# A change to a kernel

A Trainium2 kernel in raw Bass. Each change is traced through the code before it is run; then its result is given, and at the end why.

## The inputs

From the reference program:

~~~python
kernel_name = 'mk_adaln_d2_jaxref_r8_ca90e5'
~~~

The reference program's inputs, by name, type and shape:

~~~text
L0_attn_hidden_states: float32 [8, 256, 128]
L0_attn_Wq: float32 [128, 128]
L0_attn_bq: float32 [128]
L0_attn_Wv: float32 [128, 128]
L0_attn_bv: float32 [128]
L0_attn_anomaly_matrix: float32 [128, 128]
L0_ffn_router_w: float32 [128, 8]
L0_ffn_router_b: float32 [8]
L0_ffn_sw1: float32 [128, 256]
L0_ffn_sb1: float32 [256]
L0_ffn_sw2: float32 [256, 128]
L0_ffn_sb2: float32 [128]
L0_ffn_rw1: float32 [8, 128, 256]
L0_ffn_rb1: float32 [8, 256]
L0_ffn_rw2: float32 [8, 256, 128]
L0_ffn_rb2: float32 [8, 128]
L0_c: float32 [8, 128]
L0_wmod: float32 [128, 768]
L1_attn_Wq: float32 [128, 128]
L1_attn_bq: float32 [128]
L1_attn_Wk: float32 [128, 128]
L1_attn_bk: float32 [128]
L1_attn_Wv: float32 [128, 128]
L1_attn_bv: float32 [128]
L1_attn_temperature: float32 [16, 1, 1]
L1_ffn_gate_w: float32 [8, 128]
L1_ffn_w_gate: float32 [8, 128, 176]
L1_ffn_w_up: float32 [8, 128, 176]
L1_ffn_w_down: float32 [8, 176, 128]
L1_ffn_sw_gate: float32 [128, 176]
L1_ffn_sw_up: float32 [128, 176]
L1_ffn_sw_down: float32 [176, 128]
L1_ffn_shared_gate_w: float32 [1, 128]
L1_c: float32 [8, 128]
L1_wmod: float32 [128, 768]
~~~

## The kernel

This version passes the check below. Parts that the changes do not touch are left out, as marked.

~~~python
from contextlib import ExitStack
import concourse.bass as bass
from concourse import mybir
D = 128
B, S = 8, 256
TOK = B * S
NT = TOK // D
TPB = S // D
NP = B // 2
TPP = NT // NP
PT = TOK // NP
E = 8
H0 = 256
C0 = H0 // D
H1 = 176
F1 = (E + 1) * H1
C1 = -(-F1 // D)
FP = C1 * D
HEADS, DH = 16, 8
HPG = 4
NG = B * HEADS // HPG
GPB = HEADS // HPG
GPP = NG // NP
GT = HPG * DH * 2
KVR = 4
LAG = 4
GR = 4
STEPS0 = (E + 1) * C0
EPS = 1e-5
def two_block_adaln(nc, a, out, scratch):
    fp32, fp32r = mybir.dt.float32, mybir.dt.float32r
    bf16, u32 = mybir.dt.bfloat16, mybir.dt.uint32
    ACT, ALU, AX = mybir.ActivationFunctionType, mybir.AluOpType, mybir.AxisListType
    with ExitStack() as ctx:
        def sb(name, shape, dt=fp32):
            return ctx.enter_context(nc.sbuf_tensor(name, shape, dt))
        def sem(name):
            return ctx.enter_context(nc.semaphore(name))
        X = sb("X", [128, NT, D])
        SC = sb("SC", [128, NT, D])
        AO = SC
        XT = sb("XT", [128, TOK])
        XH = sb("XH", [128, 2, PT], fp32r)
        XL = sb("XL", [128, 2, PT], fp32r)
        qT = sb("qT", [128, TOK])
        with ExitStack() as early:
            def sb_early(name, shape, dt=fp32):
                return early.enter_context(nc.sbuf_tensor(name, shape, dt))
            PR = sb_early("PR", [128, NT, S])
            PRT = sb_early("PRT", [128, B, TPB, S])
            tqT = sb_early("tqT", [128, TOK])
            V = sb_early("V", [128, NT, D])
# ... lines 53 to 55 left out
        EX = sb("EX", [128, 3, HPG, 2 * S])
        VS = sb("VS", [128, 2, GPP, S], fp32r)
        KS = sb("KS", [128, 2, GPP, S], fp32r)
        HH = tqT
        ident = sb("ident", [128, 128])
        ones = sb("ones", [128, 128])
        iota = sb("iota", [128, E])
        yT = sb("yT", [128, 2, PT])
        tmp = sb("tmp", [128, 4, PT])
        hidf = tmp[:, 2:4, :]
        hidf0 = tmp
        with ExitStack() as first:
            stage0 = first.enter_context(nc.sbuf_tensor("stage0", [128, 2 * STEPS0 * D], fp32))
        with ExitStack() as between:
            EX3 = between.enter_context(nc.sbuf_tensor("EX3", [128, HPG, 2 * S], fp32))
        hidh = sb("hidh", [128, 3, PT], fp32r)
        hidl = sb("hidl", [128, 3, PT], fp32r)
        O = sb("O", [128, 2, GPB, S])
        def ex1(g, j):
            r = (g + 1) % 4
            return EX[:, r, j, :] if r < 3 else EX3[:, j, :]
        stage1 = tmp[:, :, :].rearrange("p r n -> p (r n)")[:, 0:FP]
        b0q = sb("b0q", [128, 1])
        rw0 = sb("rw0", [128, E]); rb0 = sb("rb0", [128, E])
        ub0 = sb("ub0", [128, E + 1, C0]); sb2 = sb("sb2", [128, 1])
        db0 = sb("db0", [128, D])
        w1q = sb("w1q", [128, D]); w1vk = sb("w1vk", [128, 2 * D]); b1q = sb("b1q", [128, 1])
        b1v = sb("b1v", [128, D]); b1kt = sb("b1kt", [128, 2, D])
        temp = sb("temp", [128, 2])
        rw1 = sb("rw1", [128, E + 1])
        WH = sb("WH", [128, 3 * FP], fp32r)
        WL = sb("WL", [128, 3 * FP], fp32r)
        wmod = sb("wmod", [128, 2, 6 * D])
        act_out = wmod[:, :, :].rearrange("p l n -> p (l n)").rearrange("p (r n) -> p r n", r=3)
        cT = sb("cT", [128, 2, B]); scT = sb("scT", [128, 2, B])
        G = sb("G", [128, GR, PT])
# ... lines 92 to 102 left out
        RP = 2 * TPP
# ... lines 104 to 107 left out
        W = sb("W", [128, RP, E + 1]); res = sb("res", [128, RP, E + 1])
        WT = sb("WT", [128, 2, PT])
        kvf = sb("kvf", [128, 2, 2, D])
        b1k = kvf[:, 0, 0, :]
        kvs = sb("kvs", [128, KVR, 4, D], fp32r)
        nm1 = sb("nm1", [128, 4, HPG, 2]); Z1 = sb("Z1", [128, 4, HPG, 2])
        rz1 = sb("rz1", [128, 4, HPG, 2])
        qs4 = sb("qs4", [128, 2, HPG, 2, HPG, DH])
        P = ctx.enter_context(nc.psum_tensor("P", [128, 8, PT], fp32))
        names = ["ld_c", "ld_i", "ld_mod0", "ld_mod1", "ld_b", "ld_w0", "ld_v0", "ld_up0", "ld_down0", "ld_w1", "ld_r1", "silu_done",
# ... lines 118 to 142 left out
        def per_partition(v, n):
            return v.rearrange("(p n) -> p n", n=n)
        def tiles(p):
            return range(TPP * p, TPP * p + TPP)
        def half(p):
            return slice(TPP * (p % 2), TPP * (p % 2) + TPP)
        def summed(n):
            return min(n, NP) * STEPS0 + max(n - NP, 0) * C1
        def cols(p):
            return slice(PT * p, PT * p + PT)
        def block0(i):
            return (i + E * C0) % STEPS0
        def experts_of(n):
            i = n % C1
            rows = range(i * D, i * D + D)
            return sorted({min(r // H1, E) for r in rows})
        def gate_loads(q):
            return 1 if q < NP * E else len(experts_of(q - NP * E))
        def gates_loaded(q):
            return 16 * sum(gate_loads(m) for m in range(q % GR, q + 1, GR))
        def gates_used(q):
            return C0 * (q + 1) if q < NP * E else NP * E * C0 + q - NP * E + 1
        N_LD = {"ld_c": 3, "ld_i": 1, "ld_mod0": 1, "ld_mod1": 1, "ld_b": 7, "ld_w0": 3, "ld_v0": 2, "ld_up0": 2, "ld_down0": 2, "ld_w1": 6, "ld_r1": 2}
        @block.sync
        def _(sp):
            def load(dst, src, name):
                sp.dma_start(dst, src).then_inc(s[name], 16)
            def load_x(p):
                sp.dma_start(X[:, TPP * p:TPP * p + TPP, :],
                             a["x"].rearrange("(t p) d -> p t d", p=128)[:, TPP * p:TPP * p + TPP, :]
                             ).then_inc(ld_x[p], 16)
# ... lines 174 to 217 left out
            def load_experts_1(w):
                sp.wait_ge(s["zeroed"], w + 1)
                if w < 2:
                    routed, shared = (("L1_ffn_w_gate", "L1_ffn_sw_gate"), ("L1_ffn_w_up", "L1_ffn_sw_up"))[w]
                    sp.dma_start(stage1[:, 0:E * H1].rearrange("p (e i) -> p e i", e=E),
                                 a[routed].rearrange("e d i -> d e i")).then_inc(s["stage_loaded"], 16)
                    sp.dma_start(stage1[:, E * H1:F1], a[shared]).then_inc(s["stage_loaded"], 16)
                else:
                    n = E * H1 // D
                    down = stage1.rearrange("p (c d) -> p c d", d=D)
                    sp.dma_start(down[:, 0:n, :],
                                 a["L1_ffn_w_down"].rearrange("e i d -> (e i) d").rearrange("(c p) d -> p c d", p=128)
                                 ).then_inc(s["stage_loaded"], 16)
                    sp.dma_start(down[:, n, :], a["L1_ffn_sw_down"][0:D, :]).then_inc(s["stage_loaded"], 16)
                    sp.dma_start(down[0:H1 - D, n + 1, :], a["L1_ffn_sw_down"][D:H1, :]
                                 ).then_inc(s["stage_loaded"], 16)
            def gates_store(n):
                sp.wait_ge(s["wt_sb"], n + 1)
                sp.dma_start(scratch["gw"][n, 0:E + n // NP, :], WT[0:E + n // NP, n % 2, :]).then_inc(gw_out, 16)
# ... lines 237 to 255 left out
            def kv_store(p, part=None):
                for t in tiles(p) if part is None else tiles(p)[2 * part:2 * part + 2]:
                    sp.wait_ge(s["kvs_ready"], t + 1)
                    sp.dma_start(scratch["kv"][:, t * D:(t + 1) * D, :].rearrange("o p c -> p o c"),
                                 kvs[:, t % KVR, :, :].bitcast(fp32)).then_inc(kv_out[t % KVR], 16)
            def kv_load(p, heads=range(HPG)):
                for r in range(KVR):
                    sp.wait_ge(kv_out[r], 16 * TPP * (p + 1) // KVR)
                if p >= 2:
                    sp.wait_ge(s["s1_ps"], HPG * GPP * (p - 1))
                for j in heads:
                    for dst, parts in ((VS, (0, 1, 0)), (KS, (2, 2, 3))):
                        for n, o in enumerate(parts):
                            src = scratch["kv"][o, cols(p), :].rearrange(
                                "(g j d h) c -> j d g (h c)", j=HPG, d=DH, h=2)[j]
                            sp.dma_start(dst[32 * j + DH * n:32 * j + DH * n + DH, p % 2, :, :].bitcast(fp32), src
                                         ).then_inc(kv_in[p], 16)
            def attention_out(b):
                sp.wait_ge(s["o1_ready"], GPB * (b + 1))
                for j in range(HPG):
                    dst = scratch["ao"][b * S:(b + 1) * S, :].rearrange(
                        "(g j d h) c -> j d g (h c)", j=HPG, d=DH, h=2)[j]
                    sp.dma_start(dst, O[32 * j:32 * j + DH, b % 2, :, :]).then_inc(ao_out[b], 16)
                sp.wait_ge(ao_out[b], 16 * HPG)
                sp.dma_start(AO[:, TPB * b:TPB * b + TPB, :],
                             scratch["ao"][b * S:(b + 1) * S, :].rearrange("(t p) c -> p t c", p=128)
                             ).then_inc(ao_in[b], 16)
            def store_rows(p):
                sp.wait_ge(s["z_read"], NP + p + 1)
                sp.dma_start(out.rearrange("(t p) d -> p t d", p=128)[:, TPP * p:TPP * p + TPP, :],
                             X[:, TPP * p:TPP * p + TPP, :]).then_inc(stored, 16)
# ... lines 287 to 291 left out
                    gate_load(p * E + e)
                    if p >= 2 and e == GR + 1:
                        kv_store(p - 2, 1)
                    if p >= 2 and e > GR + 1:
                        kv_load(p - 2, [2 * (e - GR - 2), 2 * (e - GR - 2) + 1])
                if p + 1 < NP:
                    gates_store(p + 1)
                    for e in range(GR):
                        gate_load((p + 1) * E + e)
                if p >= 1:
                    kv_store(p - 1, 0)
            kv_store(2, 1)
            load_experts_1(0)
            attention_out(0)
            kv_load(2)
            load_experts_1(1)
            attention_out(1)
            attention_out(2)
            kv_store(3)
            kv_load(3)
            attention_out(3)
            load_experts_1(2)
            attention_out(B - 4)
            attention_out(B - 3)
            gates_store(NP)
            for n in range(GR):
                gate_load(NP * E + n)
            attention_out(B - 2)
            attention_out(B - 1)
            for n in range(GR, NP * C1):
                p, i = divmod(n, C1)
                if p == 0 and i == 9:
# ... lines 324 to 332 left out
        def _(pool):
            nc.gpsimd.memset(ones[:, :], 1.0).then_inc(s["pool_const"], 1)
            nc.gpsimd.memset(mhalf[:, :], -0.5).then_inc(s["pool_const"], 1)
            nc.gpsimd.memset(phalf[:, :], 0.5).then_inc(s["pool_const"], 1)
# ... lines 337 to 339 left out
            def root(k, p):
                pool.wait_ge(s[f"ve_ready{k}"], p + 1)
                ts = slice(TPP * p, TPP * p + TPP)
                nc.gpsimd.tensor_tensor(rstd[:, k, ts], ve[:, k, ts], mhalf[:, 0:TPP], ALU.pow
                                        ).then_inc(s[f"rstd_ready{k}"], 1)
            def norm(p):
                pool.wait_ge(s["ss_ready"], p + 1)
                ts = slice(TPP * p, TPP * p + TPP)
                nc.gpsimd.tensor_tensor(nrm[:, ts], ss[:, ts], phalf[:, 0:TPP], ALU.pow
                                        ).then_inc(s["nrm_ready"], 1)
            def add_attention0(b):
                pool.wait_ge(s["c0_read"], b + 1)
                ts = slice(TPB * b, TPB * b + TPB)
                nc.gpsimd.tensor_tensor(X[:, ts, :], X[:, ts, :], ctmp[:, b % 2, :, :], ALU.add
                                        ).then_inc(s["x0_ready"], 1)
            def low_input(l, p):
                n = NP * l + p
                pool.wait_ge(s["xh_ready"], n + 1)
                nc.gpsimd.tensor_tensor(XL[:, p % 2, :], XT[:, cols(p)], XH[:, p % 2, :].bitcast(fp32), ALU.subtract
                                        ).then_inc(s["xl_ready"], 1)
# ... lines 360 to 376 left out
            def low_part(u, source):
                pool.wait_ge(s["high_ready"], u + 1)
                if u >= 3:
                    pool.wait_ge(s["down_done"], u - 2)
                nc.gpsimd.tensor_tensor(hidl[:, u % 3, :], source, hidh[:, u % 3, :].bitcast(fp32), ALU.subtract
                                        ).then_inc(s["low_ready"], 1)
# ... lines 383 to 391 left out
            def clear(w):
                if w == 0:
                    pool.wait_ge(s["down_done"], summed(NP))
                    pool.wait_ge(s["low_ready"], NP * STEPS0)
                else:
                    pool.wait_ge(s["w1_low"], 4 * w)
                if w < 2:
                    nc.gpsimd.memset(stage1[:, F1:FP], 0.0).then_inc(s["zeroed"], 1)
                else:
                    nc.gpsimd.memset(stage1[:, FP - D:FP], 0.0).then_inc(s["zeroed"], 1)
            def split(w, q):
                pool.wait_ge(s["stage_loaded"], 16 * (2, 4, 7)[w])
                c = slice(q * FP // 4, (q + 1) * FP // 4)
                d = slice(w * FP + q * FP // 4, w * FP + (q + 1) * FP // 4)
                nc.gpsimd.tensor_copy(WH[:, d], stage1[:, c]).then_inc(s["w1_high"], 1)
                pool.wait_ge(s["w1_high"], 4 * w + q + 1)
                nc.gpsimd.tensor_tensor(WL[:, d], stage1[:, c], WH[:, d].bitcast(fp32), ALU.subtract
                                        ).then_inc(s["w1_low"], 1)
            def queries(g):
                pool.wait_ge(s["rz_ready"], g + 1)
                pool.wait_ge(s["q1_sb"], g // GPP + 1)
                if g >= 2:
                    pool.wait_ge(s["c1_ps"], g - 1)
                q = qT[:, GT * g:GT * g + GT].rearrange("p (j d h) -> p j d h", j=HPG, d=DH)
                for h in range(2):
                    last = nc.gpsimd.tensor_tensor(
                        qs4[:, g % 2, :, h, :, :],
                        q[:, :, :, h].unsqueeze(2).broadcast_to([128, HPG, HPG, DH]),
                        rz1[:, g % 4, :, h].unsqueeze(2).unsqueeze(3).broadcast_to([128, HPG, HPG, DH]), ALU.mult)
                last.then_inc(s["qs_ready"], 1)
            def attention_residual(b):
                ts = slice(TPB * b, TPB * b + TPB)
                pool.wait_ge(ao_in[b], 16)
                nc.gpsimd.tensor_tensor(AO[:, ts, :], AO[:, ts, :],
                                        mrow1[:, b, :].unsqueeze(1).broadcast_to([128, TPB, D]), ALU.mult
                                        ).then_inc(s["gated"], 1)
                pool.wait_ge(s["gated"], b + 1)
                nc.gpsimd.tensor_tensor(X[:, ts, :], X[:, ts, :], AO[:, ts, :], ALU.add).then_inc(s["x1_ready"], 1)
            clear(0)
            for g in range(NG):
                if g == 4:
                    root(2, NP - 1)
                if g in (15, 22):
                    root(3, g // 22)
                queries(g)
                if g == 8:
                    clear(1)
                if g == 18:
                    clear(2)
                for w, quarters in enumerate(((4, 5, 6, 7), (11, 13, 15, 17), (23, 25, 26, 27))):
                    if g in quarters:
                        split(w, quarters.index(g))
                for p in range(2):
                    i = g - GPP * p
                    if i in (10, 12):
                        attention_residual(2 * p + i // 2 - 5)
                if g in (20, 26):
                    low_input(1, g // 26)
            for n in range(NP * C1):
                p, i = divmod(n, C1)
                low_part(NP * STEPS0 + n, hidf[:, n % 2, :])
                if p == 0 and i in (2, 4, 6, 8):
                    attention_residual(3 + i // 2)
                if p in (1, 2) and i == 3:
                    low_input(1, p + 1)
# ... lines 457 to 459 left out
        def _(dve):
            v = nc.vector
            step = [0]
            def link(ins):
                step[0] += 1
                ins.then_inc(s["v_step"], 1)
                dve.wait_ge(s["v_step"], step[0])
            def guard(dst, gate, tmp):
                v.tensor_scalar(tmp, gate, 0.0, 2.0, ALU.is_ge, ALU.mult)
                link(v.scalar_tensor_tensor(out=gate, in0=gate, scalar=-1.0, in1=gate, op0=ALU.mult, op1=ALU.max))
                link(v.tensor_scalar(gate, gate, 0.25, None, ALU.max))
                return v.scalar_tensor_tensor(out=dst, in0=tmp, scalar=-1.0, in1=gate,
                                              op0=ALU.add, op1=ALU.mult)
            def pair(p):
                return slice(TPP * p, TPP * p + TPP)
            def ln_stats(k, p, half=None):
                ts = {None: tiles(p), 0: tiles(p)[0:2], 1: tiles(p)[2:4]}[half]
                if k == 1:
                    dve.wait_ge(s["x0_ready"], 2 * p + (1 if half == 0 else 2))
                if k == 3:
                    dve.wait_ge(s["x1_ready"], 2 * p + (1 if half == 0 else 2))
                for t in ts:
                    last = v.bn_stats(st[:, t, :], X[:, t, :])
# ... lines 483 to 486 left out
                if half == 0:
                    return
                v.tensor_scalar(ve[:, k, pair(p)], mv[:, k, pair(p), 1], EPS, None, ALU.add
                                ).then_inc(s[f"ve_ready{k}"], 1)
            def ln_apply(k, p, half=None):
                dve.wait_ge(s[f"rstd_ready{k}"], p + 1)
                if k >= 1:
                    dve.wait_ge(s[f"xt_ps{k - 1}"], p + 1)
                for t in {None: tiles(p), 0: tiles(p)[0:2], 1: tiles(p)[2:4]}[half]:
                    last = v.tensor_scalar(SC[:, t, :], X[:, t, :], mv[:, k, t, 0:1],
                                           rstd[:, k, t:t + 1], ALU.subtract, ALU.mult)
                if half != 0:
                    last.then_inc(s[f"xn_ready{k}"], 1)
            def router_logits(l, p):
                n, n9, ts = NP * l + p, E + l, half(p)
                dve.wait_ge(s["r_ps"], n + 1)
                R = P[:, MISC, 0:TPP * n9].rearrange("p (t e) -> p t e", e=n9)
# ... lines 504 to 545 left out
            def gate_experts(l, p):
                n = NP * l + p
                dve.wait_ge(s["down_done"], summed(n + 1))
                if n >= 2:
                    dve.wait_ge(s["z_ps"], n - 1)
                bank = (bank_y0, bank_y1)[l][p]
                for h in range(2):
                    b = 2 * p + h
                    last = v.tensor_scalar(yT[:, n % 2, h * S:(h + 1) * S], P[:, bank, h * S:(h + 1) * S],
                                           sb2[:, :] if l == 0 else 0.0, mcol[:, l, 5, b:b + 1], ALU.add, ALU.mult)
                last.then_inc(s["y_sb"], 1)
            def add_experts(l, p):
                n = NP * l + p
                dve.wait_ge(s["z_ps"], n + 1)
                v.tensor_tensor(X[:, pair(p), :], X[:, pair(p), :],
                                P[:, MISC, :].rearrange("p (t d) -> p t d", d=D), ALU.add
                                ).then_inc(s["z_read"], 1)
                dve.wait_ge(s["z_read"], n + 1)
            def kv_values(t):
                n = t // 2
                dve.wait_ge(s["kv_ps"], n + 1)
                ps = P[:, bank_kv(n), (t % 2) * 2 * D:(t % 2) * 2 * D + 2 * D]
                v.tensor_tensor(kvf[:, t % 2, 0, :], ps[:, 0:D], b1v[:, :], ALU.add)
                link(v.scalar_tensor_tensor(out=kvf[:, t % 2, 1, :], in0=ps[:, D:2 * D],
                                            scalar=temp[:, t % 2:t % 2 + 1], in1=b1kt[:, t % 2, :],
                                            op0=ALU.mult, op1=ALU.add))
            def kv_parts(t):
                if t >= KVR:
                    dve.wait_ge(kv_out[t % KVR], 16 * (t // KVR))
                link(v.tensor_copy(kvs[:, t % KVR, 0:4:2, :], kvf[:, t % 2, :, :]))
                v.tensor_tensor(kvs[:, t % KVR, 1:4:2, :], kvf[:, t % 2, :, :],
                                kvs[:, t % KVR, 0:4:2, :].bitcast(fp32), ALU.subtract
                                ).then_inc(s["kvs_ready"], 1)
            def kv(*ts):
                for t in ts:
                    kv_values(t)
                    kv_parts(t)
# ... lines 583 to 595 left out
            def gate_rows():
                dve.wait_ge(s["gate_ps"], 1)
                v.tensor_copy(gr[:, :], P[0:B, bank_mod[1], ROWS_AT:ROWS_AT + 2 * D]).then_inc(s["gate_sb"], 1)
                dve.wait_ge(s["gate_sb"], 1)
                guard(gr[:, :], gr[:, :], grt[:, :]).then_inc(s["rows_ready"], 1)
            def squares_sum(p):
                dve.wait_ge(s["ss_ps"], p + 1)
                v.tensor_copy(ss[:, pair(p)], P[:, bank_ss[p], 0:TPP]).then_inc(s["ss_ready"], 1)
            def norms(p):
                dve.wait_ge(s["nrm_ready"], p + 1)
                link(v.tensor_scalar(rn[:, pair(p)], nrm[:, pair(p)], 1e-9, None, ALU.add))
                link(v.reciprocal(rn[:, pair(p)], rn[:, pair(p)]))
                if p >= 2:
                    dve.wait_ge(s["rn_ps"], p - 1)
                v.tensor_tensor(dg[:, p % 2, :, :], ident[:, :].unsqueeze(1).broadcast_to([128, TPP, D]),
                                rn[:, pair(p)].unsqueeze(2).broadcast_to([128, TPP, D]), ALU.mult
                                ).then_inc(s["dg_ready"], 1)
            def unit_input(p):
                dve.wait_ge(s["rn_ps"], p + 1)
                v.tensor_tensor(XT[:, cols(p)], XT[:, cols(p)], P[:, bank_rn[p], :], ALU.mult
                                ).then_inc(s["xt_sb0"], 1)
            def values(p):
                dve.wait_ge(s["v0_ps"], p + 1)
                v.tensor_tensor(V[:, pair(p), :],
                                P[:, bank_v0[p], :].rearrange("p (t d) -> p t d", d=D),
                                b0v[:, :].unsqueeze(1).broadcast_to([128, TPP, D]), ALU.add).then_inc(s["v0_sb"], 1)
            def maxima0(b):
                dve.wait_ge(s["s0_ps"], b + 1)
                ts = slice(TPB * b, TPB * b + TPB)
                v.tensor_reduce(nm0[:, ts], P[:, bank_s0(b), :].rearrange("p (i t) -> p i t", i=TPB),
                                AX.X, ALU.max, negate=True).then_inc(s["nm0_ready"], 1)
            def context0(b):
                dve.wait_ge(s["c0_ps"], b + 1)
# ... lines 629 to 640 left out
            def low_weights(n):
                dve.wait_ge(s["w0_high"], n + 1)
                c = slice(4 * D * n, 4 * D * n + 4 * D)
                v.tensor_tensor(WL[:, c], stage0[:, c], WH[:, c].bitcast(fp32), ALU.subtract
                                ).then_inc(s["w0_low"], 1)
            def statistics0(p):
                dve.wait_ge(ld_x[p], 16)
                ln_stats(0, p)
# ... lines 649 to 750 left out
            def maxima(g, h):
                bank = bank_s1(g, 2 * h)
                dve.wait_ge(s["s1_ps"], HPG * g + 2 * h + 2)
                v.tensor_reduce(nm1[:, g % 4, 2 * h:2 * h + 2, :],
                                P[:, bank:bank + 2, :].rearrange("p j (h s) -> p (j h) s", h=2),
                                AX.X, ALU.max, negate=True).then_inc(s["nm1_ready"], 1)
            def denominators(g):
                dve.wait_ge(s["e1_ready"], HPG * (g + 1))
                if g >= 4:
                    dve.wait_ge(s["qs_ready"], g - 3)
                v.reciprocal(rz1[:, g % 4, :, :], Z1[:, g % 4, :, :]).then_inc(s["rz_ready"], 1)
            def outputs(g):
                b = g // GPB
                dve.wait_ge(s["c1_ps"], g + 1)
                if b >= 2 and g % GPB == 0:
                    dve.wait_ge(ao_out[b - 2], 16 * HPG)
                v.tensor_copy(O[:, b % 2, g % GPB, :], P[:, BANK_C1, 0:S]).then_inc(s["o1_ready"], 1)
            maxima(0, 0)
            maxima(0, 1)
# ... lines 770 to 843 left out
        def _(act):
# ... lines 845 to 849 left out
            def modulate0(p):
                act.wait_ge(s["xt_ps0"], p + 1)
                act.wait_ge(s["mod_done"], 1)
                for h in range(2):
                    b = 2 * p + h
                    last = sc.activation(XT[:, b * S:(b + 1) * S], P[:, bank_xt0[p], h * S:(h + 1) * S],
                                         ACT.Identity, bias=mcol[:, 0, 0, b:b + 1], scale=mcol[:, 0, 1, b:b + 1])
                last.then_inc(s["hh_ready"], 1)
            def squares(p):
                act.wait_ge(s["hh_ready"], 2 * p + 1)
                sc.activation(HH[:, cols(p)], XT[:, cols(p)], ACT.Square).then_inc(s["hh_ready"], 1)
            def high_weights(n):
                c = slice(4 * D * n, 4 * D * n + 4 * D)
                sc.activation(WH[:, c], stage0[:, c], ACT.Copy).then_inc(s["w0_high"], 1)
            def queries0(p):
                act.wait_ge(s["q0_ps"], p + 1)
                sc.activation(qT[:, cols(p)], P[:, bank_q0[p], :], ACT.Identity, bias=b0q[:, :]).then_inc(s["q0_sb"], 1)
            def anomaly_queries(p):
                act.wait_ge(s["tq_ps"], p + 1)
                sc.activation(tqT[:, cols(p)], P[:, bank_tq[p], :], ACT.Copy, scale=D ** -0.5).then_inc(s["tq_sb"], 1)
            def modulate(k, p):
                l, m = ((0, 3), (1, 0), (1, 3))[k - 1]
                act.wait_ge(s[f"xt_ps{k}"], p + 1)
                for h in range(2):
                    b = 2 * p + h
                    last = sc.activation(XT[:, b * S:(b + 1) * S], P[:, MISC, h * S:(h + 1) * S], ACT.Identity,
                                         bias=mcol[:, l, m, b:b + 1], scale=mcol[:, l, m + 1, b:b + 1])
                last.then_inc(s[f"xt_sb{k}"], 1)
            def high_input(l, p):
                act.wait_ge(s[f"xt_sb{(1, 3)[l]}"], p + 1)
                if p >= 2:
                    act.wait_ge(s[("up_ps", "u_ps")[l]], (p - 1) * (STEPS0, C1)[l])
                sc.activation(XH[:, p % 2, :], XT[:, cols(p)], ACT.Copy).then_inc(s["xh_ready"], 1)
            def router_exp(l, p):
                act.wait_ge(s["rd_ready"], NP * l + p + 1)
                sc.activation(ex[:, half(p), 0:E + l], ld[:, half(p), 0:E + l], ACT.Exp).then_inc(s["rex_ready"], 1)
            def weights_out(l, p):
                n, n9 = NP * l + p, E + l
                act.wait_ge(s["wt_clear"], 1)
                act.wait_ge(s["wt_ps"], n + 1)
                sc.activation(WT[0:n9, p % 2, :], P[0:n9, MISC, :], ACT.Copy).then_inc(s["wt_sb"], 1)
            def numerators(b):
                act.wait_ge(s["nm0_ready"], b + 1)
                for i in range(TPB):
                    t = TPB * b + i
                    sc.activation(PR[:, t, :], P[:, bank_s0(b), i * S:(i + 1) * S], ACT.Exp,
                                  bias=nm0[:, t:t + 1], accum_out=Z0[:, t:t + 1]).then_inc(s["p0_ready"], 1)
            def numerators_back(b):
                act.wait_ge(s["pt_ps"], b + 1)
                sc.activation(PRT[:, b, :, :], P[:, bank_pt(b), :].rearrange("p (j q) -> p j q", j=TPB),
                              ACT.Copy).then_inc(s["pt_sb"], 1)
# ... lines 901 to 948 left out
            def queries_out(p):
                act.wait_ge(s["q1_ps"], p + 1)
                sc.activation(qT[:, cols(p)], P[:, MISC, :], ACT.Identity, bias=b1q[:, :]).then_inc(s["q1_sb"], 1)
            def high_part(u, source):
                if u >= 3:
                    act.wait_ge(s["down_done"], u - 2)
                sc.activation(hidh[:, u % 3, :], source, ACT.Copy).then_inc(s["high_ready"], 1)
            act.wait_ge(s["ld_b"], 16 * N_LD["ld_b"])
            act.wait_ge(s["ld_w1"], 16 * N_LD["ld_w1"])
            def high0(u):
                p, i = divmod(u, STEPS0)
                if i >= C0:
                    act.wait_ge(s["bc_read"], p * E * C0 + i - C0 + 1)
                    high_part(u, hidf0[:, u % 4, :])
                else:
                    act.wait_ge(s["act_ready"], u + 1)
                    high_part(u, act_out[:, u % 3, :])
            for u in range(NP * STEPS0):
# ... lines 967 to 969 left out
                if i < C0 and p >= 1:
                    act.wait_ge(s["low_ready"], (p - 1) * STEPS0 + C0)
                sc.activation(act_out[:, u % 3, :] if i < C0 else P[:, bank_up(u), :], P[:, bank_up(u), :], ACT.Gelu,
                              bias=ub0[:, e, c:c + 1]).then_inc(s["act_ready"], 1)
# ... lines 974 to 1013 left out
            def high1(n):
                act.wait_ge(s["bc_read"], NP * E * C0 + n + 1)
                high_part(base + n, hidf[:, n % 2, :])
            for n in range(NP * C1):
                p, i = divmod(n, C1)
                act.wait_ge(s["g_ps"], n + 1)
                if n >= 3:
                    act.wait_ge(s["u_read"], n - 2)
                else:
                    act.wait_ge(s["low_ready"], base)
                sc.activation(act_out[:, n % 3, :], P[:, bank_g(n), :], ACT.Silu).then_inc(s["gact_ready"], 1)
# ... lines 1025 to 1039 left out
        def _(pe):
            mm = nc.tensor.matmul
            reader = {}
            def claim(bank, who, value):
                if bank in reader:
                    pe.wait_ge(*reader[bank])
                reader[bank] = (s[who], value)
            def split_mm(bank, w, m, xh, xl, start, stop):
                mm(P[:, bank, :], WH[:, w:w + m], xh, start=start, stop=False)
                mm(P[:, bank, :], WL[:, w:w + m], xh, start=False, stop=False)
                return mm(P[:, bank, :], WH[:, w:w + m], xl, start=False, stop=stop)
            def modulation(k):
                l, m0, m1 = ((0, 0, 2), (0, 2, 6), (1, 0, 6))[k]
                for m in range(m0, m1):
                    at = mod_at[k] + (m - m0) * B
                    last = mm(P[:, bank_mod[k], at:at + B], wmod[:, l, m * D:(m + 1) * D],
                              scT[:, l, :], start=True, stop=True)
                last.then_inc(s["mod_ps"], 1)
                reader[bank_mod[k]] = (s["mod_sb"], min(2 * k, 2) + 1)
            def warm_up(n):
                for _ in range(n):
                    mm(P[:, BANK_WARM, 0:2 * D], ones[:, 0:D // 2].bitcast(bf16), ones[:, :].bitcast(bf16),
                       start=True, stop=True)
            def transpose_tokens(k, p, bank):
                pe.wait_ge(s[f"xn_ready{k}"], p + 1)
                claim(bank, f"xt_sb{k}", p + 1)
                for i, t in enumerate(tiles(p)):
                    last = nc.tensor.transpose(P[:, bank, i * D:(i + 1) * D], SC[:, t, :], ident[:, :])
                last.then_inc(s[f"xt_ps{k}"], 1)
            def transpose0(p):
                transpose_tokens(0, p, bank_xt0[p])
                reader[bank_xt0[p]] = (s["hh_ready"], 2 * p + 1)
            def gate_rows():
                for l in range(2):
                    at = ROWS_AT + l * D
                    last = mm(P[0:B, bank_mod[1], at:at + D], scT[:, l, :], wmod[:, l, 2 * D:3 * D],
                              start=True, stop=True)
                last.then_inc(s["gate_ps"], 1)
            def squares_sum(p):
                pe.wait_ge(s["pool_const"], 3)
                pe.wait_ge(s["hh_ready"], 2 * p + 2)
                claim(bank_ss[p], "ss_ready", p + 1)
                for i, t in enumerate(tiles(p)):
                    last = mm(P[:, bank_ss[p], i:i + 1], HH[:, t * D:(t + 1) * D], ones[:, 0:1], start=True, stop=True)
                last.then_inc(s["ss_ps"], 1)
            def norms(p):
                pe.wait_ge(s["dg_ready"], p + 1)
                claim(bank_rn[p], "xt_sb0", p + 1)
                mm(P[:, bank_rn[p], :], ones[:, :], dg[:, p % 2, :, :].rearrange("p t d -> p (t d)"),
                   start=True, stop=True).then_inc(s["rn_ps"], 1)
            def project_q0(p):
                pe.wait_ge(s["xt_sb0"], p + 1)
                claim(bank_q0[p], "q0_sb", p + 1)
                mm(P[:, bank_q0[p], :], w0q[:, :], XT[:, cols(p)], start=True, stop=True).then_inc(s["q0_ps"], 1)
            def project_v0(p):
                claim(bank_v0[p], "v0_sb", p + 1)
                for i, t in enumerate(tiles(p)):
                    last = mm(P[:, bank_v0[p], i * D:(i + 1) * D], XT[:, t * D:(t + 1) * D], w0v[:, :],
                              start=True, stop=True)
                last.then_inc(s["v0_ps"], 1)
            def anomaly_queries(p):
                pe.wait_ge(s["q0_sb"], p + 1)
                claim(bank_tq[p], "tq_sb", p + 1)
                mm(P[:, bank_tq[p], :], w0a[:, :], qT[:, cols(p)], start=True, stop=True).then_inc(s["tq_ps"], 1)
            def scores0(b):
                pe.wait_ge(s["tq_sb"], b // 2 + 1)
                claim(bank_s0(b), "p0_ready", TPB * (b + 1))
                for i in range(TPB):
                    t = TPB * b + i
                    last = mm(P[:, bank_s0(b), i * S:(i + 1) * S], qT[:, t * D:(t + 1) * D],
                              tqT[:, b * S:(b + 1) * S], start=True, stop=True)
                last.then_inc(s["s0_ps"], 1)
            def transpose_numerators(b):
                pe.wait_ge(s["p0_ready"], TPB * (b + 1))
                claim(bank_pt(b), "pt_sb", b + 1)
                for j in range(TPB):
                    for i in range(TPB):
                        last = nc.tensor.transpose(P[:, bank_pt(b), j * S + i * D:j * S + (i + 1) * D],
                                                   PR[:, TPB * b + i, j * D:(j + 1) * D], ident[:, :])
                last.then_inc(s["pt_ps"], 1)
            def context0(b):
                pe.wait_ge(s["pt_sb"], b + 1)
                pe.wait_ge(s["v0_sb"], b // 2 + 1)
                claim(bank_c0(b), "c0_read", b + 1)
                for i in range(TPB):
                    for j in range(TPB):
                        last = mm(P[:, bank_c0(b), i * D:(i + 1) * D], PRT[:, b, j, i * D:(i + 1) * D],
                                  V[:, TPB * b + j, :], start=(j == 0), stop=(j == TPB - 1))
                last.then_inc(s["c0_ps"], 1)
            def route(l, p):
                n, n9, k = NP * l + p, E + l, (1, 3)[l]
                pe.wait_ge(s[f"xt_sb{k}"], p + 1)
                claim(MISC, "rd_ready", n + 1)
                for i, t in enumerate(tiles(p)):
                    last = mm(P[:, MISC, i * n9:(i + 1) * n9], XT[:, t * D:(t + 1) * D],
                              (rw0, rw1)[l][:, :], start=True, stop=True)
                last.then_inc(s["r_ps"], 1)
            def weights_back(l, p):
                n, n9 = NP * l + p, E + l
                pe.wait_ge(s["w_ready"], n + 1)
                claim(MISC, "wt_sb", n + 1)
                for i, t in enumerate(tiles(p)):
                    last = nc.tensor.transpose(P[0:n9, MISC, i * D:(i + 1) * D],
                                               W[:, TPP * (p % 2) + i, 0:n9], ident[:, :])
                last.then_inc(s["wt_ps"], 1)
            def tokens_back(l, p):
                n = NP * l + p
                pe.wait_ge(s["y_sb"], n + 1)
                claim(MISC, "z_read", n + 1)
                for i in range(TPP):
                    last = nc.tensor.transpose(P[:, MISC, i * D:(i + 1) * D], yT[:, n % 2, i * D:(i + 1) * D],
                                               ident[:, :])
                last.then_inc(s["z_ps"], 1)
            def project_q(p):
                pe.wait_ge(s["xt_sb2"], p + 1)
                claim(MISC, "q1_sb", p + 1)
                mm(P[:, MISC, :], w1q[:, :], XT[:, cols(p)], start=True, stop=True).then_inc(s["q1_ps"], 1)
            def project_kv(n):
                claim(bank_kv(n), "kvs_ready", 2 * n + 2)
                for i in range(2):
                    t = 2 * n + i
                    last = mm(P[:, bank_kv(n), i * 2 * D:(i + 1) * 2 * D], XT[:, t * D:(t + 1) * D],
                              w1vk[:, :], start=True, stop=True)
                last.then_inc(s["kv_ps"], 1)
# ... lines 1164 to 1230 left out
            context0(7)
            pe.wait_ge(s["w0_low"], -(-STEPS0 // 4))
            pe.wait_ge(s["ld_b"], 16 * N_LD["ld_b"])
            pe.wait_ge(s["ld_w1"], 16 * N_LD["ld_w1"])
            def down0(u):
                p, i = divmod(u, STEPS0)
                if u == 0:
                    pe.wait_ge(s["w0_low"], 2 * STEPS0 // 4)
                if i == 0:
                    claim(bank_y0[p], "y_sb", p + 1)
                pe.wait_ge(s["high_ready"], u + 1)
                pe.wait_ge(s["low_ready"], u + 1)
                last = split_mm(bank_y0[p], (STEPS0 + block0(i)) * D, D, hidh[:, u % 3, :], hidl[:, u % 3, :],
                                i == 0, i == STEPS0 - 1)
                last.then_inc(s["down_done"], 1)
                if i == C0:
                    pe.wait_ge(s["wt_sb"], p + 1)
                    mm(P[:, bank_y0[p], :], db0[:, :], WT[:, p % 2, :], start=False, stop=False)
            for u in range(NP * STEPS0):
                p, i = divmod(u, STEPS0)
                if i == 0:
                    pe.wait_ge(s["xl_ready"], p + 1)
                if i < C0:
                    claim(bank_up(u), "act_ready", u + 1)
                else:
                    claim(bank_up(u), "bc_read", p * E * C0 + i - C0 + 1)
                split_mm(bank_up(u), block0(i) * D, D, XH[:, p % 2, :], XL[:, p % 2, :], True, True
                         ).then_inc(s["up_ps"], 1)
                if u >= LAG:
                    down0(u - LAG)
                if p + 1 < NP:
                    if i == 2:
# ... lines 1263 to 1267 left out
                if p >= 1:
# ... lines 1269 to 1274 left out
                    if i == 17:
                        project_kv(2 * p - 2)
                if p >= 2 and i == 3:
                    project_kv(2 * p - 3)
            def scores(g, half):
                p = g // GPP
                if g % GPP == 0:
                    pe.wait_ge(kv_in[p], 16 * 6 * HPG)
                for j in (2 * half, 2 * half + 1):
                    claim(bank_s1(g, j), "e1_ready", HPG * g + j + 1)
                    for h in range(2):
                        last = mm(P[:, bank_s1(g, j), h * S:(h + 1) * S],
                                  KS[32 * j:32 * j + 3 * DH, p % 2, g % GPP, h * D:(h + 1) * D],
                                  VS[32 * j:32 * j + 3 * DH, p % 2, g % GPP, :], start=True, stop=True)
                    last.then_inc(s["s1_ps"], 1)
            def context(g, h):
                if h == 0:
                    claim(BANK_C1, "o1_ready", g + 1)
                    pe.wait_ge(s["qs_ready"], g + 1)
                for j in range(HPG):
                    last = mm(P[32 * j:32 * j + 32, BANK_C1, 0:S],
                              qs4[:, g % 2, j, h, :, :].rearrange("p r d -> p (r d)"),
                              ex1(g, j)[:, h * S:(h + 1) * S], start=(h == 0), stop=(h == 1))
                if h == 1:
                    last.then_inc(s["c1_ps"], 1)
            scores(0, 0)
            down0(NP * STEPS0 - 4)
            scores(0, 1)
            for u in range(NP * STEPS0 - 3, NP * STEPS0):
                down0(u)
            scores(1, 0)
            project_kv(2 * NP - 3)
            def gate_up(n):
                p, i = divmod(n, C1)
                if i == 0:
                    pe.wait_ge(s["xl_ready"], NP + p + 1)
                claim(bank_u(n), "bc_read", NP * E * C0 + n + 1)
                split_mm(bank_u(n), FP + i * D, D, XH[:, p % 2, :], XL[:, p % 2, :], True, True).then_inc(s["u_ps"], 1)
                claim(bank_g(n), "gact_ready", n + 1)
                split_mm(bank_g(n), i * D, D, XH[:, p % 2, :], XL[:, p % 2, :], True, True).then_inc(s["g_ps"], 1)
            for g in range(NG):
                if g == NG - 1:
                    pe.wait_ge(s["w1_low"], 12)
                    gate_up(0)
                for half in range(2):
                    if g + 1 < NG and (g, half) != (0, 0):
                        scores(g + 1, half)
                    if g >= 2:
                        context(g - 2, half)
                if g == 2:
                    tokens_back(0, NP - 1)
                if g == 6:
                    transpose_tokens(2, NP - 1, MISC)
                if g in (7, 11):
                    project_kv(2 * NP - 2 + g // 11)
                if g == 18:
                    pe.wait_ge(s["ld_r1"], 16 * N_LD["ld_r1"])
                if g in (18, 24):
                    transpose_tokens(3, g // 24, MISC)
                if g in (20, 26):
                    route(1, g // 26)
                if g == 21:
                    project_q(NP - 1)
                if g == 27:
                    weights_back(1, 0)
            for half in range(2):
                context(NG - 2, half)
            gate_up(1)
            for half in range(2):
                context(NG - 1, half)
            base = NP * STEPS0
            def down1(n):
                p, i = divmod(n, C1)
                u = base + n
                if i == 0:
                    claim(bank_y1[p], "y_sb", NP + p + 1)
                pe.wait_ge(s["high_ready"], u + 1)
                pe.wait_ge(s["low_ready"], u + 1)
                last = split_mm(bank_y1[p], 2 * FP + i * D, D, hidh[:, u % 3, :], hidl[:, u % 3, :],
                                i == 0, i == C1 - 1)
                last.then_inc(s["down_done"], 1)
            for n in range(NP * C1):
                p, i = divmod(n, C1)
                if n >= 2:
                    gate_up(n)
                if n >= LAG:
                    down1(n - LAG)
                if n == 2:
                    weights_back(1, 1)
                if p in (1, 2):
                    if i == 2:
                        transpose_tokens(3, p + 1, MISC)
                    if i == 4:
                        route(1, p + 1)
                    if i == 11:
                        weights_back(1, p + 1)
                if p >= 1 and i == 7:
                    tokens_back(1, p - 1)
            for n in range(NP * C1 - LAG, NP * C1):
                down1(n)
            tokens_back(1, NP - 1)
bank_xt0 = [4, 5, 5, 5]
bank_ss = [2, 1, 2, 6]
bank_rn = [7, 2, 7, 6]
bank_q0 = [4, 4, 6, 7]
bank_v0 = [7, 7, 7, 6]
bank_tq = [6, 6, 7, 6]
bank_mod = [0, 3, 3]
mod_at = [0, 0, 4 * B]
ROWS_AT = 2 * D
BANK_WARM = 7
MISC = 7
BANK_C1 = 6
bank_y0 = [5, 6, 5, 6]
bank_y1 = [5, 4, 5, 4]
def bank_up(u):
    return u % 4
def bank_kv(n):
    return 4 if n < 2 * NP - 3 else MISC
def bank_s0(b):
    return b % 2
def bank_pt(b):
    return 2 + b % 2
def bank_c0(b):
    return 4 + b % 2
def bank_s1(g, j):
    return 2 * ((2 * g + j // 2) % 3) + j % 2
def bank_g(n):
    return (3, 1)[n % 2]
def bank_u(n):
    return (2, 0, 6)[n % 3]
_NAMED = ["L0_wmod", "L1_wmod", "L0_attn_anomaly_matrix", "L0_attn_bq", "L0_attn_bv",
          "L0_ffn_router_w", "L0_ffn_router_b", "L0_ffn_sw1", "L0_ffn_sw2", "L0_ffn_sb2",
          "L0_ffn_rw1", "L0_ffn_rw2", "L0_ffn_rb2", "L1_attn_Wq", "L1_attn_Wk", "L1_attn_Wv",
          "L1_attn_bq", "L1_attn_bk", "L1_attn_bv", "L1_ffn_w_gate", "L1_ffn_w_up",
          "L1_ffn_w_down", "L1_ffn_sw_gate", "L1_ffn_sw_up", "L1_ffn_sw_down"]
def kernel(**inputs):
    import numpy as np
    import concourse.bacc as bacc
    from concourse.bass_utils import run_bass_kernel_spmd as run
    arrays = {n: np.ascontiguousarray(inputs[n]) for n in _NAMED}
    def put(name, array):
        arrays[name] = np.ascontiguousarray(array)
    put("x", np.asarray(inputs["L0_attn_hidden_states"]).reshape(TOK, D))
    put("c0T", np.asarray(inputs["L0_c"]).T)
    put("c1T", np.asarray(inputs["L1_c"]).T)
# ... lines 1421 to 1430 left out
    aps = {n: nc.dram_tensor(f"in_{n}", v.shape, mybir.dt.float32, kind="ExternalInput").ap()
           for n, v in arrays.items()}
    out = nc.dram_tensor("out", (TOK, D), mybir.dt.float32, kind="ExternalOutput").ap()
    scratch = {"kv": nc.dram_tensor("kv_parts", (4, TOK, D), mybir.dt.float32, kind="Internal").ap(),
               "gr": nc.dram_tensor("gate_cols", (2, B, D), mybir.dt.float32, kind="Internal").ap(),
               "gw": nc.dram_tensor("gate_rows", (2 * NP, E + 1, PT), mybir.dt.float32, kind="Internal").ap(),
               "ao": nc.dram_tensor("attention_rows", (TOK, D), mybir.dt.float32, kind="Internal").ap()}
    two_block_adaln(nc, aps, out, scratch)
    r = run(nc, [{f"in_{n}": v for n, v in arrays.items()}], core_ids=[0])
    return r.results[0]["out"].reshape(B, S, D)
~~~

## The check

Each version is built for the chip and then run in the instruction-level simulator with its race detector on. The run must end, and the outputs must be finite and agree with the reference within bounds. A version can fail by a data race, a semaphore race, a deadlock, NaN or inf, wrong values, a read of memory that it has not written, or a refusal by the build. The simulator fills memory that was never written with NaN and refuses most reads of bytes that still belong to an earlier tile. The race detector takes semaphore waits and drains, with what follows from them, as order. Queue order serves between TensorE's matmuls and transposes, except in the row-tile case below; on another engine it does not order a compute instruction's write after an earlier compute instruction's read, whatever the distance. It also counts as data races, when nothing orders them, two engines on one PSUM bank and 32-partition quadrant, reads included; two matmuls from different row tiles of one tiling mode into one bank and quadrant; and two Pool instructions in which different Q7 cores both read or both write the same 16 partitions, the cores being counted from each operand's start partition. A wait on an engine's compute instruction covers its earlier compute instructions. Most reads of SBUF or PSUM bytes last written under another tensor's name are refused, padding included.

## Change 1, to the kernel above

~~~diff
--- before.py
+++ after.py
@@ -72,7 +72,7 @@
         hidl = sb("hidl", [128, 3, PT], fp32r)
         O = sb("O", [128, 2, GPB, S])
         def ex1(g, j):
-            r = (g + 1) % 4
+            r = (g + 2) % 4
             return EX[:, r, j, :] if r < 3 else EX3[:, j, :]
         stage1 = tmp[:, :, :].rearrange("p r n -> p (r n)")[:, 0:FP]
         b0q = sb("b0q", [128, 1])
@@ -304,8 +304,8 @@
             load_experts_1(0)
             attention_out(0)
             kv_load(2)
+            attention_out(1)
             load_experts_1(1)
-            attention_out(1)
             attention_out(2)
             kv_store(3)
             kv_load(3)
@@ -438,7 +438,7 @@
                     clear(1)
                 if g == 18:
                     clear(2)
-                for w, quarters in enumerate(((4, 5, 6, 7), (11, 13, 15, 17), (23, 25, 26, 27))):
+                for w, quarters in enumerate(((4, 5, 6, 7), (14, 15, 16, 17), (23, 25, 26, 27))):
                     if g in quarters:
                         split(w, quarters.index(g))
                 for p in range(2):
@@ -1060,6 +1060,9 @@
                 for _ in range(n):
                     mm(P[:, BANK_WARM, 0:2 * D], ones[:, 0:D // 2].bitcast(bf16), ones[:, :].bitcast(bf16),
                        start=True, stop=True)
+            def dense(bank):
+                mm(P[:, bank, :], ones[:, 0:D // 2].bitcast(bf16),
+                   ones[:, :].bitcast(bf16).unsqueeze(1).broadcast_to([128, 2, 2 * D]), start=True, stop=True)
             def transpose_tokens(k, p, bank):
                 pe.wait_ge(s[f"xn_ready{k}"], p + 1)
                 claim(bank, f"xt_sb{k}", p + 1)
@@ -1290,6 +1293,8 @@
             def context(g, h):
                 if h == 0:
                     claim(BANK_C1, "o1_ready", g + 1)
+                    for _ in range(HPG if g < NG - 2 else 0):
+                        dense(BANK_C1)
                     pe.wait_ge(s["qs_ready"], g + 1)
                 for j in range(HPG):
                     last = mm(P[32 * j:32 * j + 32, BANK_C1, 0:S],
@@ -1297,13 +1302,6 @@
                               ex1(g, j)[:, h * S:(h + 1) * S], start=(h == 0), stop=(h == 1))
                 if h == 1:
                     last.then_inc(s["c1_ps"], 1)
-            scores(0, 0)
-            down0(NP * STEPS0 - 4)
-            scores(0, 1)
-            for u in range(NP * STEPS0 - 3, NP * STEPS0):
-                down0(u)
-            scores(1, 0)
-            project_kv(2 * NP - 3)
             def gate_up(n):
                 p, i = divmod(n, C1)
                 if i == 0:
@@ -1312,6 +1310,13 @@
                 split_mm(bank_u(n), FP + i * D, D, XH[:, p % 2, :], XL[:, p % 2, :], True, True).then_inc(s["u_ps"], 1)
                 claim(bank_g(n), "gact_ready", n + 1)
                 split_mm(bank_g(n), i * D, D, XH[:, p % 2, :], XL[:, p % 2, :], True, True).then_inc(s["g_ps"], 1)
+            scores(0, 0)
+            down0(NP * STEPS0 - 4)
+            scores(0, 1)
+            for u in range(NP * STEPS0 - 3, NP * STEPS0):
+                down0(u)
+            scores(1, 0)
+            project_kv(2 * NP - 3)
             for g in range(NG):
                 if g == NG - 1:
                     pe.wait_ge(s["w1_low"], 12)
@@ -1321,6 +1326,10 @@
                         scores(g + 1, half)
                     if g >= 2:
                         context(g - 2, half)
+                if g < 2:
+                    pe.wait_ge(s["y_sb"], NP)
+                    for _ in range(HPG):
+                        dense(BANK_C1)
                 if g == 2:
                     tokens_back(0, NP - 1)
                 if g == 6:
@@ -1337,9 +1346,10 @@
                     project_q(NP - 1)
                 if g == 27:
                     weights_back(1, 0)
+            gate_up(1)
             for half in range(2):
                 context(NG - 2, half)
-            gate_up(1)
+            gate_up(2)
             for half in range(2):
                 context(NG - 1, half)
             base = NP * STEPS0
@@ -1355,7 +1365,7 @@
                 last.then_inc(s["down_done"], 1)
             for n in range(NP * C1):
                 p, i = divmod(n, C1)
-                if n >= 2:
+                if n >= 3:
                     gate_up(n)
                 if n >= LAG:
                     down1(n - LAG)
@@ -1386,7 +1396,7 @@
 MISC = 7
 BANK_C1 = 6
 bank_y0 = [5, 6, 5, 6]
-bank_y1 = [5, 4, 5, 4]
+bank_y1 = [5, 6, 5, 6]
 def bank_up(u):
     return u % 4
 def bank_kv(n):
@@ -1402,7 +1412,7 @@
 def bank_g(n):
     return (3, 1)[n % 2]
 def bank_u(n):
-    return (2, 0, 6)[n % 3]
+    return (2, 0, 4)[n % 3]
 _NAMED = ["L0_wmod", "L1_wmod", "L0_attn_anomaly_matrix", "L0_attn_bq", "L0_attn_bv",
           "L0_ffn_router_w", "L0_ffn_router_b", "L0_ffn_sw1", "L0_ffn_sw2", "L0_ffn_sb2",
           "L0_ffn_rw1", "L0_ffn_rw2", "L0_ffn_rb2", "L1_attn_Wq", "L1_attn_Wk", "L1_attn_Wv",
~~~

### Trace

1. The hunks, in order.
 - `ex1`: slot rotation goes from `(g + 1) % 4` to `(g + 2) % 4` (EX, EX3).
 - sync: `attention_out(1)` moves ahead of `load_experts_1(1)` (o1_ready, zeroed, stage_loaded).
 - Pool: the second split goes from g = 11, 13, 15, 17 to 14, 15, 16, 17 (w1_high, w1_low).
 - New `dense(bank)`: a bf16 matmul of `ones` with a step-0 moving operand.
 - `context`: four dense calls into bank 6 for g < 30.
 - The startup calls move below the definition of `gate_up`.
 - g < 2: wait y_sb >= 4, then four dense calls into bank 6.
 - `gate_up(1)` goes before context(30), `gate_up(2)` before context(31); the later loop starts at n = 3.
 - `bank_y1` becomes 5, 6, 5, 6; `bank_u` becomes 2, 0, 4.

2. EX3 occupies the bytes freed by stage0, and hidh and hidl are allocated over them afterwards. EX3 is 4*512*4 = 8192 B; hidh is 3*512*4 = 6144 B, so EX3 covers all of hidh and hidl's slot 0 (2048 B). Old users are g = 2, 6, ..., 30; new users are g = 1, 5, ..., 29. Can exp(1) write while `down0(71)` still reads hidh? `scores(1, 0)` follows `for u in range(NP * STEPS0 - 3, NP * STEPS0)`, and an exp of group 1 needs its s1_ps value. The Trainium skill on TensorE says that matmuls start and complete in program order, so that count covers down0(71). Pool's hidh read and hidl write for u = 71 are covered too, since down0 waits `s["low_ready"], u + 1`. The first use closes, provided the unseen exp follows s1_ps, which it must to have data.

3. The last use: does high1(0) write hidh slot 0 after context(29) has read EX3? The ACT lines around it are partly left out. Formerly the last reader was context(30), so whatever orders high1(0) must imply a PE event at or after context(30): c1_ps = 31, or gate_up(1)'s u_ps or g_ps = 2, or something later. gate_up(1) has moved ahead of context(30), so an order through g_ps = 2 would no longer cover context(30). The last EX3 reader is now context(29), issued in trip g = 31, and gate_up(1) follows that trip. Each of those events still lies behind context(29), so the two hunks fit together.

4. The other EX slots: g = 0, 1, 2, 3, 4 give r = 2, 3, 0, 1, 2. Reuse distance remains four, as before. EX is 24576 B, laid over PR (16384 B) and half of PRT; PE's context0(7), the last reader there, precedes every score. Writer and reader both go through `ex1(g, j)`, as far as shown; the exp body is left out.

5. Sync order. attention_out(1) waits o1_ready 8, hence context(7), issued at PE g = 9, needing qs_ready 8 from Pool g = 7. Could Pool be held first by the delayed load? At g = 8 `clear(1)` needs w1_low 4, made by splits at 4 to 7. At g = 10 and 12 it needs ao_in[0] and ao_in[1], both now ahead of the load. The first need for stage_loaded 64 is g = 14. zeroed 2 was given at g = 8, so no cycle arises.

6. The later split: quarters 0 to 3 at 14, 15, 16, 17 give w1_low 5, 6, 7, 8. `clear(2)` at g = 18 waits 8 and meets it. attention_out(2) then feeds residual(2) at g = 18 from context(11); kv_store(3) and kv_load(3) come before scores(24), with s1_ps 64 produced by scores(15). The queue moves on.

7. `dense`: `ones[:, 0:64]` as bf16 is 128 stationary columns; the moving operand is [128, 2, 256], 512 columns, into 512 fp32, one bank. bf16 words of 1.0f are 0 and 1.0, so results are finite. Pool writes `ones`, and PE waited pool_const 3 in squares_sum. The step-0 moving axis is an ordinary free-dimension step; the output is written 2-D with the same count. Whether the builder compares shapes rather than counts is not printed, a small remaining risk.

8. Dense in context(g): `claim(BANK_C1, "o1_ready", g + 1)` waits o1_ready g first, so DVE's read of context(g-1) in bank 6 is over. Could the dense values leak into the context sum? The h = 0 matmuls have start=True in all four quadrants on columns 0:256; the skill on PSUM says this clears bits and overwrites there. Dense comes only before h = 0, and the scores between h = 0 and h = 1 use banks 0 to 5. Columns 256 to 511 are not read by `P[:, BANK_C1, 0:S]`. Dense and context both use all 128 rows, so no row-tile conflict appears.

9. Dense at g < 2: bank 6 last held y0 of pair 3, read by gate_experts(0, 3), which signals y_sb 4. The added wait orders this. Can it deadlock? Previously y_sb 4 was first awaited at context(0), after scores(2) and scores(3, 0); now PE stops after scores(1, 1). gate_experts(0, 3) itself needs down_done 72, already issued, and z_ps 2. If DVE took maxima(2, 0) before it, PE would never issue scores(2). The DVE order after `maxima(0, 1)` is left out, so this stays open; maxima(1, *) and kv(10, 11) ahead of it would be satisfiable, since scores(1, 1) and project_kv(5) are already issued.

10. Banks at the end. scores(30, 1) uses banks 2 and 3, scores(31, 0) banks 4 and 5, scores(31, 1) banks 0 and 1.
 - gate_up(0): u 2, g 3, claims e1_ready 123 and 124.
 - gate_up(1): u 0, g 1, claims 127 and 128. exp(31) reuses g = 27's slot, and context(27) is issued at g = 29, so PE does not withhold that input.
 - gate_up(2): u 4, claim 125; g 3, claim gact_ready 1. silu(0) needs g_ps 1 and low_ready 72, neither from context(31).
 - gate_up(3): u bank 2, claiming bc_read 65.

 DVE and ACT keep their order; a printed dependency of exp(31) or silu(0) on context(30) or context(31) is not present.

11. Expert sums: y1 in 5, 6, 5, 6; u in 2, 0, 4; g in 3, 1; MISC 7. All disjoint. Pair 1 begins on bank 6 at down1(13), whose claim waits o1_ready 32. `gate_experts` reads through `bank_y1`. The loop calls gate_up from 3 to 51, so with the three early ones each n from 0 to 51 is issued once, in order. Weight bytes are ready, since `w1_low` 12 precedes gate_up(0).

12. Moving the startup block below `def gate_up` changes definitions only; its calls retain their order and waits.

13. Weighing: no printed line shows a failure. The riskiest accesses are EX3 over hidh, closed by down0(71) preceding scores(1, 0) and by gate_up(1) following context(29), and dense into bank 6, closed by the o1_ready claim and y_sb. The leading doubt is the early y_sb wait against unseen DVE order, which would be a deadlock; the operand shape comes next. A pass is the forecast.

Verdict before the run: it passes the check (chance of passing: 80 in 100).

### Result

The version passed the check. It also gave the right result on a Trainium2 chip.

## Why change 1 passed

A near version failed with a data race:

~~~text
RaceCondition: Single-core race (core 0)
WRITE(hidh) without proper synchronization with prior op READ(EX3) which is PE instruction #1407, but this WRITE is only synchronized with PE instructions through #1406.
Prior Instruction I-6390 :  PE Matmult wait:S[qs_ready]>=31 out=[dt.float32@P_set+3072:[[4096, 32], [1, 256]]] in=[dt.float32@EX3_set:[[2048, 128], [1, 256]], dt.float32@qs4_set:[[512, 128], [1, 32]]] start_tensor_calc=True stop_tensor_calc=False tile_size=(128, 32) tile_position=(0, 0) 
[cut]
~~~

From that version to this one:

~~~diff
--- before.py
+++ after.py
@@ -73,5 +73,5 @@
         O = sb("O", [128, 2, GPB, S])
         def ex1(g, j):
-            r = (g + 1) % 4
+            r = (g + 2) % 4
             return EX[:, r, j, :] if r < 3 else EX3[:, j, :]
         stage1 = tmp[:, :, :].rearrange("p r n -> p (r n)")[:, 0:FP]
~~~

EX3 and `hidh` share bytes: EX3 is allocated and released before `hidh`, so the last context that reads EX3 must finish before `high_part(base + 0)` writes `hidh` slot 0.

With `r = (g + 2) % 4`, `r` is 3 for g = 1, 5, ..., 29. `context(29)` is issued in trip g = 31, before `gate_up(1)`. The Trainium skill on TensorE says matmuls complete in program order, so an increment on `gate_up(1)` covers every EX3 read.

The near version kept `(g + 1) % 4`, which makes `r` 3 for g = 2, 6, ..., 30. Its message names the reader: a wait `qs_ready>=31`, output at 3072 (bank 6), input at EX3's start, tile position (0, 0), start set. That is `context(30)`, h = 0, j = 0. The `hidh` write was ordered only through PE #1406, one instruction earlier. The event that covers this is likely `gate_up(1)`'s `g_ps` value 2, since `gate_up(1)` comes immediately before `context(30)`; the ACT lines that would show it are left out. Before the change `gate_up(1)` stood after `context(30)`, which on that reading protected the old rotation.

The deciding rule is the message's: a write that reuses bytes needs an order after their last reader. The near version on a chip: not run.

The trace in hindsight. The forecast was right. Step 3 decided it: it saw that an order through `g_ps` = 2 no longer covers `context(30)`, and that the rotation moves the last EX3 reader to `context(29)`, ahead of `gate_up(1)`. The near message bears this out.

One detail of step 4 is wrong, without effect on the forecast: by its own layout EX covers only b = 0 to 3 of PRT, so `context0(7)`, which reads `PRT[:, 7]`, is not a reader of those bytes; the last PE reader there is `transpose_numerators(7)`, which reads PR and which `context0(7)` follows through pt_sb 8, so the order still holds. Recounted: claims 123, 124, 127, 128, 125 and 65; EX3 at 8192 B over 6144 B of `hidh` plus 2048 B of `hidl`.

Step 3 inferred the ACT order from left-out lines; step 4 left the exp body unseen; step 9 left the DVE order after `maxima(0, 1)` open. The passing run settles that the y_sb wait does not deadlock, and that the build takes the operand shape doubted in step 7.

To carry over. When work whose semaphore releases a buffer's bytes is moved ahead of other matmuls, list the last reader of every tensor sharing those bytes and check that it is still issued before the releasing increment; a ring rotation can decide which reader is last.
